# A change to a kernel

A Trainium2 kernel in raw Bass. Each change is traced through the code before it is run; then its result is given, and at the end why.

## The inputs

From the reference program:

~~~python
kernel_name = 'mk_vit_tower_d1_tok_img1024_r4_3bfeac'
~~~

The reference program's inputs, by name, type and shape:

~~~text
x: float32 [16, 4, 128, 256]
L0_tok_w1: float32 [32, 128]
L0_tok_b1: float32 [32]
L0_tok_w2: float32 [512, 32]
L0_tok_b2: float32 [512]
L0_attn_W_qkv: float32 [768, 256]
L0_attn_b_qkv: float32 [768]
L0_attn_W_o: float32 [256, 256]
L0_attn_b_o: float32 [256]
L0_ffn_gate_w: float32 [64, 256]
L0_ffn_gate_bias: float32 [64]
L0_ffn_eg_w: float32 [64, 128, 256]
L0_ffn_eu_w: float32 [64, 128, 256]
L0_ffn_ed_w: float32 [64, 256, 128]
L0_ffn_sg_w: float32 [256, 256]
L0_ffn_su_w: float32 [256, 256]
L0_ffn_sd_w: float32 [256, 256]
~~~

## The kernel

This version passes the check below. Parts that the changes do not touch are left out, as marked.

~~~python
import concourse.bass as bass
from concourse import mybir
from contextlib import ExitStack
F32 = mybir.dt.float32
BF16 = mybir.dt.bfloat16
I32 = mybir.dt.int32
ALU = mybir.AluOpType
ACT = mybir.ActivationFunctionType
AX = mybir.AxisListType.X
SP, PE, POOL = mybir.EngineType.SP, mybir.EngineType.PE, mybir.EngineType.Pool
SCALAR, VECTOR = mybir.EngineType.Activation, mybir.EngineType.DVE
P = 128
NB = 16
NG = 4
D = 256
KT = D // P
TOKENS = NB * P
HID = 32
HEADS, HD = 16, 16
GH = 4
NGRP = HEADS // GH
E, INTER, TOPK = 64, 128, 6
EG, TOPG = 8, 4
EPS = 1e-5
BIG = 3.0e38
# ... lines 26 to 33 stand in the diff
NT = TURNS * U
# ... lines 35 to 46 stand in the diff
def wait(eng, sem, n):
    if not isinstance(n, int) or n > 0:
        eng.wait_ge(sem, n)
# ... lines 50 to 56 stand in the diff
        def psum(name):
            return ctx.enter_context(nc.psum_tensor(name, [P, 512], F32))
        def sem(name):
            return ctx.enter_context(nc.semaphore(name))
        const_sb = sb("const_sb", [P, C_COLS])
        def c(name, rows=P):
            at, n = C_AT[name]
            return const_sb[0:rows, at:at + n]
        ident = c("ident")
        ident_b = sb("ident_b", [P, P], BF16)
        causal_b = sb("causal_b", [P, GH, P], BF16)
# ... lines 68 to 74 stand in the diff
        b2_sb = sb("b2_sb", [P, NG])
        wqkv_sb = sb("wqkv_sb", [P, KT, 3 * D])
        bqkv_sb = sb("bqkv_sb", [P, 6])
        bv_wide = sb("bv_wide", [P, KT, P])
        wo_sb = sb("wo_sb", [P, KT, D])
# ... lines 80 to 92 left out
        h_all = sb("h_all", [P, NB, D])
# ... lines 94 to 100 left out
        kmask = sb("kmask", [P, 2, HEADS, P])
# ... lines 102 to 104 left out
        prob = sb("prob", [P, 2, GH, P])
        probt = sb("probt", [P, 2, GH, P])
        ot_sb = sb("ot_sb", [P, NGRP, P])
# ... lines 108 to 114 stand in the diff
        gmx = sb("gmx", [P, EG + TOPG])
        gmx8 = sb("gmx8", [P, 8])
# ... lines 117 to 119 left out
        top8 = sb("top8", [P, 8])
        topr = sb("topr", [P, E + 2])
# ... lines 122 to 128 stand in the diff
        wraw = sb("wraw", [P, TOPK])
        wjunk = sb("wjunk", [P, TOPK, E])
        slot_ix = sb("slot_ix", [P, 2, TOPK], I32)
# ... lines 132 to 143 stand in the diff
        slot_i = sb("slot_i", [1, NTAB + U], I32)
# ... lines 145 to 163 stand in the diff
        s = {}
        def S(name):
            if name not in s:
                s[name] = sem(name)
            return s[name]
        weights_in = {name: S(f"{name}_in") for name in ("w1", "b1", "w2", "b2", "wqkv", "bqkv", "wo", "bo", "gbias",
# ... lines 170 to 176 stand in the diff
                     "prob_transposed", "probt_ready", "pv_done", "ot_ready", "ot_turned", "c2_chain", "o_ready",
                     "o_transposed", "ont_ready", "bias_added", "proj_done", "ln_chain", "x2_ready",
# ... lines 179 to 200 stand in the diff
                step(b, b % 2)
            with eng.Fori(2, 6) as i:
                for par in range(2):
                    step(2 * i + par, par)
# ... lines 205 to 212 left out
        def tile_loop(eng, engine, step, first, drain):
            for t in range(first, U):
                step(0, t, t, False)
            last = eng.value_load(last_turn[0:1, 0:1], min_val=0, max_val=TURNS - 1)
            with eng.Fori(1, TURNS) as i:
                with eng.If(i < last + 1):
                    for q in range(U):
                        step(i, q, U * i + q, False)
            for q in range(drain):
                step(last + 1, q, U * last + (U + q), True)
            return last
        def loaded(src, engine, most):
            why = "the table's making bounds it for any counts"
            _, vals = nc.values_load_multi_w_load_instructions(src, engines=[engine], min_val=0, max_val=max(most),
# ... lines 227 to 236 stand in the diff
                sp.dma_start(x_sb[:, j, :, :], x[j].rearrange("g c d -> c g d")).then_inc(x_in[j], 16)
                if j == 0:
# ... lines 239 to 242 left out
            sp.dma_start(const_sb[:], const).then_inc(const_in, 16)
# ... lines 244 to 246 left out
            sp.dma_start(bo_sb[:], bo.to_broadcast([P, D])).then_inc(weights_in["bo"], 16)
            for j in range(1, 4):
                sp.dma_start(x_sb[:, 4 * j:4 * j + 4, :, :].rearrange("p b g d -> p (b g) d"),
                             x[4 * j:4 * j + 4].rearrange("b g c d -> c (b g) d")).then_inc(x_in[3 + j], 16)
            sp.dma_start(gbias_sb[:], gbias.to_broadcast([P, E])).then_inc(weights_in["gbias"], 16)
            sp.dma_start(gate_sb[:], gate).then_inc(weights_in["gate"], 16)
# ... lines 253 to 271 stand in the diff
            def load_tile(i, q, t, tail):
                u, uq = t + 1, (q + 1) % U
                at, slot, ex, fresh = loaded(tab_i[0:1, ds(u, 1), :].rearrange("p a b -> p (a b)"), SP,
                                             (SLOTS, RING - 1, E - 1, 1))
# ... lines 276 to 296 stand in the diff
                v, a, d = b + 1, b + 2, b - 3
                if has(v):
                    pool.wait_ge(S("ln1_done"), v + 1)
                    hb = h_all[:, ds(v, 1), :].rearrange("p a d -> p (a d)")
                    nc.gpsimd.tensor_tensor(hb, hb, bo_sb[:], ALU.add).then_inc(S("bias_added"), 1)
                if has(d):
                    pool.wait_ge(S("row_ready"), d + 1)
                    pool.sem_inc(S("pool_step"), 1)
                    for k in range(TOPK):
# ... lines 306 to 312 stand in the diff
                    for m in range(2):
                        nc.gpsimd.tensor_tensor(
                            kmask[:, par, 8 * m:8 * m + 8, :],
                            kt[:, par, m, :].unsqueeze(1).to_broadcast([P, 8, P]),
# ... lines 317 to 333 stand in the diff
            def sum_image(b):
                act.wait_ge(x_in[min(b, 3 + b // 4)], 16)
                if summed[0]:
                    act.wait_ge(S("sum_act"), summed[0])
                summed[0] += 1
                nc.scalar.activation(junk, x_sb[:, b, :, :].rearrange("p g d -> p (g d)"), ACT.Identity,
                                     accum_out=xsum[:, b:b + 1]).then_inc(S("sum_act"), 1)
            def mixing_tanh(part):
                lo, hi = PARTS[part]
                act.wait_ge(S("tok_hid"), 2 * part + 1)
                nc.scalar.activation(gel[:, 3, lo:hi], gel[:, 2, lo:hi], ACT.Tanh, scale=0.7978845608028654).then_inc(
                    S("tok_tanh"), 1)
            def mixing_exp(part):
                lo, hi = PARTS[part]
                act.wait_ge(S("tok_shift"), part + 1)
# ... lines 349 to 354 left out
            def shared_tanh(j):
                for m in range(2):
                    act.wait_ge(S("gu_done"), 4 * j + m + 1)
                    wait(act, S("sh_chain"), 2 * (j - 1) + m + 1)
                    nc.scalar.activation(sth[:, m, :], psG[m][:], ACT.Tanh, scale=0.5).then_inc(S("gu_tanh"), 1)
            def step(b, par):
                a, v, cc, d, q = b + 2, b + 1, b - 1, b - 2, 1 - par
# ... lines 362 to 366 left out
                def exp(img, g):
# ... lines 368 to 370 left out
                    for j in range(GH):
                        last = nc.scalar.activation(prob[:, sp, j, :], psS[sp][:, j * P:(j + 1) * P], ACT.Exp,
                                                    bias=nmax[:, sp, j:j + 1], scale=HD ** -0.5)
                    last.then_inc(S("exp_done"), 1)
                def turn(g):
# ... lines 376 to 439 left out
                if isinstance(b, int) and b == 0:
                    mixing_tanh(1)
# ... lines 442 to 453 stand in the diff
                u = t + 1
                if not tail:
                    act.wait_ge(S("xt_done"), u + 1)
                    wait(act, S("up_done"), u - 1)
                    nc.scalar.copy(xt[:, (q + 1) % 2].rearrange("p a k -> p (a k)"),
                                   psT[(q + 1) % 2][:, 0:D]).then_inc(S("xt_ready"), 1)
                if has(t, 0, NT) and not tail:
                    act.wait_ge(S("up_done"), t + 1)
                    wait(act, S("h_ready"), t - 1)
                    nc.scalar.activation(silu[:, q % 2, :], psS[q % 2][:, 0:INTER], ACT.Silu).then_inc(
                        S("silu_done"), 1)
                if has(t - 1, 0, NT):
                    act.wait_ge(S("h_turned"), t)
# ... lines 467 to 477 stand in the diff
            def link(ins, chain, base, count):
                count[0] += 1
                ins.then_inc(S(chain), 1)
                dve.wait_ge(S(chain), base + count[0])
            def start(chain):
# ... lines 483 to 490 stand in the diff
            nc.vector.memset(nt_f[:, 0:1], 1.0)
            nc.vector.memset(tabf[:, 0:1], -1.0)
# ... lines 493 to 495 left out
            def sum_image(b):
                dve.wait_ge(x_in[min(b, 3 + b // 4)], 16)
                nc.vector.reduce_sum(xsum[:, b:b + 1], x_sb[:, b, :, :].rearrange("p g d -> p (g d)"),
                                     axis=AX).then_inc(S("sum_dve"), 1)
            def lk(ins):
                link(ins, "tok_chain", 0, tok)
            def hidden(part):
                lo, hi = PARTS[part]
                n, at = hi - lo, psC if part else psA
                dve.wait_ge(weights_in["b1"], 16)
                dve.wait_ge(S("tok_h"), part + 1)
# ... lines 507 to 510 left out
                nc.vector.tensor_tensor(g[2], g[0], g[1], ALU.mult).then_inc(S("tok_hid"), 1)
# ... lines 512 to 515 left out
                        nc.vector.tensor_copy(causal_b[:, k, :], c("causal"))
                    nc.vector.tensor_copy(before_b[:], c("before"))
                    nc.vector.tensor_copy(upto_b[:], c("upto", E)).then_inc(S("consts_ready"), 1)
# ... lines 519 to 524 left out
            def weights(part):
                lo, hi = PARTS[part]
                n, at = hi - lo, psC if part else psA
# ... lines 528 to 546 left out
            def image(t, img):
                return t[:, ds(img, 1), :].rearrange("p a d -> p (a d)")
# ... lines 549 to 560 left out
            def root(k, lo, hi, base):
                v, y, r, z = (rs[:, n, lo:hi] for n in range(4))
                dve.wait_ge(S("ln_chain"), base + k)
                def done(ins):
                    ins.then_inc(S("ln_chain"), 1)
# ... lines 566 to 587 left out
            def apply(src, dst, which):
                return nc.vector.tensor_scalar(dst, src, mv[:, which, 0:1], rs[:, 1, which:which + 1],
                                               ALU.subtract, ALU.mult)
# ... lines 591 to 613 left out
            def route(d, q, k):
# ... lines 615 to 625 left out
                def done(ins):
                    ins.then_inc(S("g_chain"), 1)
                if k == 1:
                    done(nc.vector.tensor_reduce(gmx[:, 0:EG], score[:].rearrange("p (g e) -> p g e", g=EG),
                                                 axis=AX, op=ALU.max))
# ... lines 631 to 644 left out
                elif k == 8:
                    nc.vector.tensor_scalar(sel_b[:, q, :], topr[:, 0:E], -BIG, None, ALU.is_equal).then_inc(
                        S("sel_ready"), 1)
                    done(nc.vector.reduce_sum(tsum[:], top8[:, 2:8], axis=AX))
                elif k == 9:
                    done(nc.vector.tensor_scalar(tsum[:], tsum[:], 1e-8, None, ALU.add))
# ... lines 651 to 658 stand in the diff
                if k == 0:
# ... lines 660 to 666 stand in the diff
                    nc.vector.tensor_tensor(key[:], key0[:], sel_b[:, q, :], ALU.mult).then_inc(S("d_chain"), 1)
                elif k == 2:
                    dve.wait_ge(S("d_chain"), 2)
                    nc.vector.max(key8[:], key[:]).then_inc(S("d_chain"), 1)
# ... lines 671 to 677 stand in the diff
                            out=wjunk[:, n, :], in0=key[:], scalar=key8[:, n:n + 1], in1=masked[:, q, 0:E],
# ... lines 679 to 686 stand in the diff
                    nc.vector.scalar_tensor_tensor(out=sth[:, m, :], in0=sth[:, m, :], scalar=1.0, in1=psG[m][:],
                                                   op0=ALU.add, op1=ALU.mult).then_inc(S("sh_mul"), 1)
            def shared_mul(j):
                for m in range(2):
# ... lines 691 to 693 left out
                    nc.vector.scalar_tensor_tensor(out=sht[:, j % 2, m, :], in0=sth[:, m, :], scalar=0.5,
                                                   in1=psU[m][:], op0=ALU.mult, op1=ALU.mult).then_inc(
                        S("sh_chain"), 1)
            def shared_out(j):
                for n in range(4):
                    hb = h_all[:, 4 * j + n, :]
                    dve.wait_ge(S("shared_done"), 4 * j + n + 1)
                    nc.vector.tensor_tensor(hb, hb, psD[n % 2][:, 0:D], ALU.add).then_inc(S("h2_ready"), 1)
            def step(b, par):
                a, v, cc, d, e, q = b + 3, b + 1, b - 1, b - 2, b - 3, 1 - par
# ... lines 704 to 777 left out
                at = ln[0]
                for w in range(lo, hi):
                    dve.wait_ge(S("ln_chain"), at)
                    norm_step(nc.vector.bn_aggr(mv[:, w, :], st[:, w, :]))
                at = ln[0]
# ... lines 783 to 791 left out
                if has(a):
                    dve.wait_ge(S("ln_chain"), at + ROOT + 1)
                    wait(dve, S("xn_transposed"), a - 1)
                    apply(image(h_all, a), xn[:, q, :], 0).then_inc(S("ln1_done"), 1)
# ... lines 796 to 802 stand in the diff
                    shared_gate(0)
                    shared_mul(0)
                if isinstance(b, int) and b == NB + 2:
                    shared_out(0)
            dve.wait_ge(weights_in["bqkv"], 16)
            nc.vector.tensor_copy(bv_wide[:], bqkv_sb[:, 4:6].unsqueeze(2).to_broadcast([P, KT, P])).then_inc(
                S("bv_spread"), 1)
            for n in range(2):
# ... lines 811 to 813 left out
                dve.wait_ge(S("mix_chain"), NG)
                nc.vector.bn_stats(st[:, n, :], image(h_all, n)).then_inc(S("ln_chain"), 1)
# ... lines 816 to 820 left out
            for n in range(2):
                dve.wait_ge(S("ln_chain"), 4 + ROOT + 1)
                apply(image(h_all, n), xn[:, n, :], n).then_inc(S("ln1_done"), 1)
            dve.wait_ge(weights_in["bo"], 16)
            dve.wait_ge(S("bv_projected"), 1)
            nc.vector.tensor_tensor(bo_sb[:], bo_sb[:], psC[:, 0:D], ALU.add).then_inc(S("bias_joined"), 1)
            image_loop(dve, step, -1, NB + 2)
            tn = [0]
# ... lines 829 to 841 stand in the diff
            nc.vector.tensor_scalar(past[:], c("tile", E), cum[:, 0:1], None, ALU.is_ge).then_inc(S("t_rows"), 1)
            dve.wait_ge(S("t_past"), 1)
# ... lines 844 to 854 stand in the diff
            lt(nc.vector.tensor_copy(tabf[:, 1:NTAB + 1], rank))
            nc.vector.tensor_single_scalar(tab_i[:, :, 1], rank_i[:], RING - 1, ALU.bitwise_and)
            lt(nc.vector.tensor_single_scalar(slot_i[:, 2:NTAB + 2], rank_i[:], RING - 1, ALU.bitwise_and))
            nc.vector.tensor_tensor(tab_i[:, :, 3], tabf[:, 1:NTAB + 1], tabf[:, 0:NTAB],
                                    ALU.not_equal).then_inc(S("tab_ready"), 1)
            lt(nc.vector.tensor_scalar(live[:], psX[0:1, 0:NTAB:U][:, 0:TURNS + 1], float(E), None, ALU.is_lt))
            lt(nc.vector.reduce_sum(live[:, 0:1], live[:, 0:TURNS], axis=AX))
            nc.vector.tensor_scalar(last_turn[:], live[:, 0:1], -1.0, None, ALU.add).then_inc(S("tab_ready"), 1)
            nc.vector.tensor_copy(turn_slots[:, :, 0:U],
                                  slot_i[:, 0:(TURNS + 1) * U].rearrange("p (t u) -> p t u", u=U))
# ... lines 865 to 874 stand in the diff
                shared_mul(j)
                shared_out(j)
# ... lines 877 to 910 stand in the diff
                return nc.tensor.matmul(*a, **k)
            def both(dst, lhs, rhs):
                for k in range(KT):
                    last = mm(dst, lhs(k), rhs(k), start=k == 0, stop=k == KT - 1)
                return last
            def mixing_in(part):
                lo, hi = PARTS[part]
                n, at = hi - lo, psC if part else psA
# ... lines 919 to 921 left out
                mm(at[0:HID, 0:n], w1_sb[:], xsum[:, lo:hi], start=True, stop=True).then_inc(S("tok_h"), 1)
            def mixing_out(part):
                lo, hi = PARTS[part]
                n, at = hi - lo, psC if part else psA
                pe.wait_ge(weights_in["w2"], 16)
                pe.wait_ge(S("tok_hid"), 2 * part + 2)
                for g in range(NG):
                    last = mm(at[:, g * n:(g + 1) * n], w2_sb[:, g, :], gel[:, 4, lo:hi], start=True, stop=True)
                last.then_inc(S("tok_w"), 1)
# ... lines 931 to 953 left out
            FIRST_CHUNK = {(NB, 1): 0, (NB, 3): 1, (NB + 1, 1): 2, (NB + 1, 2): 3, (NB + 2, 1): 4}
            def shared_between(b, k):
                part = FIRST_CHUNK.get((b, k)) if isinstance(b, int) else None
# ... lines 957 to 960 left out
            def step(b, par):
                a, v, cc, d, e, q = b + 2, b + 1, b - 1, b - 2, b - 3, 1 - par
# ... lines 963 to 975 left out
                def turn(g):
# ... lines 977 to 979 left out
                    for j in range(GH):
                        last = nc.tensor.transpose(psT[sp][:, j * P:(j + 1) * P], prob[:, sp, j, :], ident)
                    last.then_inc(S("prob_transposed"), 1)
                def pv(g):
# ... lines 984 to 988 left out
                    for j in range(GH):
                        last = mm(psO[32 * j:32 * j + 32, g * P:(g + 1) * P], vaug[:, par, GH * g + j, :],
                                  probt[:, sp, j, :], start=True, stop=True)
                    last.then_inc(S("pv_done"), 1)
                def two(dst, src, done):
                    for k in range(KT):
                        last = nc.tensor.transpose(dst[:, k * P:(k + 1) * P], src[:, k * P:(k + 1) * P], ident)
                    last.then_inc(S(done), 1)
                def project(which):
                    for m in which:
                        last = both(psA[:, m * P:(m + 1) * P], lambda k: wqkv_sb[:, k, m * P:(m + 1) * P],
                                    lambda k: xnt[:, par, k, :])
                    last.then_inc(S("qk_done"), 1)
                if has(b):
                    turn(0)
# ... lines 1004 to 1010 stand in the diff
                    for g in range(NGRP):
                        last = nc.tensor.transpose(psX[:, g * P:(g + 1) * P], ot_sb[:, g, :], ident)
                    last.then_inc(S("ot_turned"), 1)
# ... lines 1014 to 1020 left out
                if has(b):
                    turn(1)
                    scores(b, 3, par)
                shared_between(b, 0)
# ... lines 1025 to 1031 stand in the diff
                    two(psA, xn[:, par, :], "xn_transposed")
                if has(cc):
                    pe.wait_ge(S("o_ready"), cc + 1)
# ... lines 1035 to 1043 left out
                if has(d):
                    pe.wait_ge(S("x2t_ready"), 2 * d + 2)
                    both(psX[:, 0:E], lambda k: x2t[:, k, :], lambda k: gate_sb[:, k, :]).then_inc(
# ... lines 1047 to 1049 left out
                if has(cc):
                    pe.wait_ge(S("ont_ready"), cc + 1)
                    wait(pe, S("x2_ready"), cc)
                    both(psC[:, D:2 * D], lambda k: ont[:, k, :], lambda k: wo_sb[:, k, :]).then_inc(
# ... lines 1054 to 1069 left out
                    project((0, 1))
                if isinstance(b, int) and b == 0:
# ... lines 1072 to 1091 stand in the diff
                        shared_down(j)
# ... lines 1093 to 1099 stand in the diff
                u = t + 1
                if not tail:
                    uq = (q + 1) % U
                    pe.wait_ge(xt_in[uq], 16 * (i + (q + 1) // U) + 16)
                    wait(pe, S("xt_ready"), u - 1)
                    for k in range(KT):
                        last = nc.tensor.transpose(psT[uq % 2][:, k * P:(k + 1) * P],
                                                   xring[:, uq, k * P:(k + 1) * P], ident)
                    last.then_inc(S("xt_done"), 1)
# ... lines 1109 to 1111 left out
                if has(t, 0, NT) and not tail:
                    pe.wait_ge(S("xt_ready"), t + 1)
                    pe.wait_ge(w_in[q], 16 * i + 16)
                    wait(pe, S("h_ready"), t - 1)
                    both(psS[q % 2][:, 0:2 * INTER], lambda k: xt[:, q % 2, k, :],
                         lambda k: wring[:, ds(slots[q + 2], 1), k * 2 * INTER:(k + 1) * 2 * INTER]).then_inc(
# ... lines 1118 to 1123 left out
                    nc.tensor.transpose(ps[4 + vq][:, 0:P], hm[:, vq, :], ident).then_inc(S("h_turned"), 1)
                v = t - 2
                if has(v, 0, NT):
                    vq = q % 2
                    pe.wait_ge(S("ht_ready"), v + 1)
                    wait(pe, S("y_ready"), v - 1)
                    mm(ps[6 + vq][:, 0:D], ht[:, vq, :], wring[:, ds(slots[q], 1), KT * 2 * INTER:WCOLS],
                       start=True, stop=True).then_inc(S("down_done"), 1)
# ... lines 1132 to 1134 left out
def kernel(x, L0_tok_w1, L0_tok_b1, L0_tok_w2, L0_tok_b2, L0_attn_W_qkv, L0_attn_b_qkv, L0_attn_W_o, L0_attn_b_o,
# ... lines 1136 to 1144 left out
    def put(name, v):
        at, n = C_AT[name]
        const[:, at:at + n] = v
    p = np.arange(P)
    put("ident", np.eye(P))
# ... lines 1150 to 1164 stand in the diff
    bqkv = np.asarray(L0_attn_b_qkv)
    arrays = dict(
        x=np.asarray(x), w1t=np.ascontiguousarray(np.asarray(L0_tok_w1).T), b1=np.asarray(L0_tok_b1)[:, None],
        w2t=np.ascontiguousarray(np.asarray(L0_tok_w2).reshape(P, NG, HID).transpose(2, 1, 0)),
# ... lines 1169 to 1181 left out
~~~

## The check

Each version is built for the chip and then run in the instruction-level simulator with its race detector on. The run must end, and the outputs must be finite and agree with the reference within bounds. A version can fail by a data race, a semaphore race, a deadlock, NaN or inf, wrong values, a read of memory that it has not written, or a refusal by the build. The simulator fills memory that was never written with NaN and refuses most reads of bytes that still belong to an earlier tile. The race detector takes semaphore waits and drains, with what follows from them, as order. Queue order serves between TensorE's matmuls and transposes, except in the row-tile case below; on another engine it does not order a compute instruction's write after an earlier compute instruction's read, whatever the distance. It also counts as data races, when nothing orders them, two engines on one PSUM bank and 32-partition quadrant, reads included; two matmuls from different row tiles of one tiling mode into one bank and quadrant; and two Pool instructions in which different Q7 cores both read or both write the same 16 partitions, the cores being counted from each operand's start partition. A wait on an engine's compute instruction covers its earlier compute instructions. Most reads of SBUF or PSUM bytes last written under another tensor's name are refused, padding included.

## Change 1, to the kernel above

~~~diff
--- before.py
+++ after.py
@@ -26,8 +26,8 @@
 NEG = -1.0e30
 REGION = TOKENS + P
 SLOTS = E * REGION
-ROW = D + 2 * TOPK + 1
-W_AT, S_AT, ID_AT = D, D + TOPK, D + 2 * TOPK
+ROW = D + 2
+W_AT, TO_AT = D, D + 1
 NTILES = (TOKENS * TOPK - E) // P + E
 U = 12
 TURNS = -(-NTILES // U)
@@ -35,12 +35,13 @@
 SLOTS_AT = -(-(U + 2) // 4) * 4
 NTAB = NT + 2
 RING = 8
-NACC = 3
+NY = 4
+NFIN = 10
 WCOLS = KT * 2 * INTER + D
 _at = 0
 C_AT = {}
-for _name, _n in (("ident", P), ("causal", P), ("before", P), ("head", 8), ("ebase", E), ("ids", NB),
-                  ("pad", ROW), ("upto", E), ("tile", NTAB), ("part", 1)):
+for _name, _n in (("ident", P), ("causal", P), ("before", P), ("head", 8), ("ebase", E),
+                  ("dest", NB * TOPK), ("pad", ROW), ("upto", E), ("tile", NTAB)):
     C_AT[_name] = (_at, _n)
     _at += _n
 C_COLS = _at
@@ -50,7 +51,7 @@
 def build(nc, x, w1t, b1, w2t, b2, wqkv, bqkv, wo, bo, gate, gbias, sgu, sd, wexp, const, out):
     ds = bass.ds
     slots_dram = nc.dram_tensor("slot_rows", (SLOTS + P, ROW), F32, kind="Internal").ap()
-    acc_dram = [nc.dram_tensor(f"acc{a}", (TOKENS + P, D), F32, kind="Internal").ap() for a in range(NACC)]
+    y_dram = nc.dram_tensor("y_rows", (P + TOKENS * TOPK, D), F32, kind="Internal").ap()
     with ExitStack() as ctx:
         def sb(name, shape, dt=F32):
             return ctx.enter_context(nc.sbuf_tensor(name, shape, dt))
@@ -68,7 +69,6 @@
         before_b = sb("before_b", [P, P], BF16)
         ones_b = sb("ones_b", [P, P], BF16)
         upto_b = sb("upto_b", [E, E], BF16)
-        ones_f = sb("ones_f", [P, P])
         w1_sb = sb("w1_sb", [P, HID])
         b1_sb = sb("b1_sb", [HID, 1])
         w2_sb = sb("w2_sb", [HID, NG, P])
@@ -108,7 +108,7 @@
         rden = sb("rden", [P, HEADS])
         o_sb = sb("o_sb", [P, D])
         ont = sb("ont", [P, KT, P])
-        row = sb("row", [P, 2, ROW])
+        row = sb("row", [P, 2, TOPK, ROW])
         x2t = sb("x2t", [P, KT, P])
         gth = sb("gth", [P, E])
         score = sb("score", [P, E])
@@ -122,7 +122,7 @@
         tsum = sb("tsum", [P, 1])
         tinv = sb("tinv", [P, 2])
         sel_b = sb("sel_b", [P, 2, E], BF16)
-        selsum = sb("selsum", [P, E], BF16)
+        selsum = sb("selsum", [P, E + 1], BF16)
         key0 = sb("key0", [P, E])
         key = sb("key", [P, E])
         key8 = sb("key8", [P, 8])
@@ -132,12 +132,13 @@
         late = x_sb[:, :, 2:4, :].rearrange("p b g d -> p b (g d)")
         sth, sht = late[:, 0:2, :], late[:, 2:6, :].rearrange("p (t m) n -> p t m n", t=2)
         cnt_i = sb("cnt_i", [E, 2], I32)
-        nt_f = sb("nt_f", [E, 3])
+        n_f = sb("n_f", [E, 1])
+        n_first = sb("n_first", [1, 1])
+        nt_f = sb("nt_f", [E, 4])
         nt_b = sb("nt_b", [E, 1], BF16)
         cum = sb("cum", [E, 1])
         past = sb("past", [E, NTAB])
-        pad_ix = sb("pad_ix", [1, E], I32)
-        tab = sb("tab", [1, 4, NTAB])
+        tab = sb("tab", [1, 5, NTAB])
         tabf = sb("tabf", [1, NTAB + 1])
         tab_i = sb("tab_i", [1, NTAB, 4], I32)
         rank_i = sb("rank_i", [1, NTAB], I32)
@@ -145,19 +146,15 @@
         turn_slots = sb("turn_slots", [1, TURNS + 1, SLOTS_AT], I32)
         live = sb("live", [1, TURNS + 1])
         last_turn = sb("last_turn", [1, 1], I32)
-        myslot = sb("myslot", [P, NTAB])
         wring = sb("wring", [P, RING, WCOLS])
         free = kmask[:].rearrange("p t h k -> p (t h k)")
         xring = free[:, 0:U * ROW].rearrange("p (r n) -> p r n", n=ROW)
-        y = free[:, U * ROW:U * ROW + NACC * D].rearrange("p (a n) -> p a n", n=D)
+        y = sb("y", [P, NY, D])
         spare = wring[:].rearrange("p r n -> p (r n)")
-        junk, zeros = spare[:, 0:NG * D], spare[:, NG * D:NG * D + 1024]
+        junk = spare[:, 0:NG * D]
         flat = x_sb[:].rearrange("p b g d -> p (b g d)")
         xt = prob[:, :, 0:KT, :]
         silu, hm, ht = probt[:, :, 0, :], probt[:, :, 1, :], probt[:, :, 2, :]
-        wtile = sb("wtile", [P, U, 1])
-        token_ix = sb("token_ix", [P, U, 1], I32)
-        wtj = sb("wtj", [P, U, TOPK])
         ps = [psum(f"ps{i}") for i in range(8)]
         psS, psT, psO, psA, psX, psC = ps[0:2], ps[2:4], ps[4], ps[5], ps[6], ps[7]
         psG, psU, psD = ps[0:2], ps[2:4], ps[4:6]
@@ -170,7 +167,7 @@
                                                          "gate", "sgu", "sd")}
         const_in = S("const_in")
         x_in = [S(f"x_in{i}") for i in range(7)]
-        for name in ("consts_ready", "zeros_ready", "sum_act", "sum_dve", "tok_chain", "tok_hid", "tok_tanh",
+        for name in ("consts_ready", "sum_act", "sum_dve", "tok_chain", "tok_hid", "tok_tanh",
                      "tok_h", "bv_spread", "bv_projected", "bias_joined", "tok_w", "tok_shift", "tok_exp",
                      "mix_chain", "ln1_done", "xn_transposed", "xnt_ready", "qk_done", "q_ready", "k_ready",
                      "kmask_ready", "v_done", "v_ready", "scores_done", "max_done", "nmax_ready", "exp_done",
@@ -179,22 +176,19 @@
                      "x2_transposed", "x2t_ready", "gate_done", "gate_tanh", "g_chain", "score_read", "sel_ready",
                      "pos_done", "key_read", "d_chain", "pool_step", "gu_done", "gu_tanh", "sh_chain", "sh_mul",
                      "shared_done", "h2_ready", "row_ready", "t_chain", "t_count", "t_cum", "t_past", "t_rows",
-                     "t_rowf", "t_bcast", "tab_ready", "pad_ready", "myslot_ready", "xt_done", "xt_ready",
-                     "up_done", "silu_done", "h_ready", "h_turned", "ht_ready", "down_done", "wt_done", "y_ready",
-                     "fin_chain", "fin_ready"):
+                     "tab_ready", "xt_done", "xt_ready",
+                     "up_done", "silu_done", "h_ready", "h_turned", "ht_ready", "down_done", "y_ready",
+                     "fin_sum", "fin_ready"):
             S(name)
         scattered = [S(f"scattered{i}") for i in range(2)]
-        acc_zero = S("acc_zero")
-        padded = [S(f"padded{k}") for k in range(2)]
+        padded = S("padded")
         w_in = [S(f"w_in{q}") for q in range(U)]
         xt_in = [S(f"xt_in{q}") for q in range(U)]
-        added = [S(f"added{a}") for a in range(NACC)]
+        y_out = [S(f"y_out{a}") for a in range(NY)]
         stored = S("stored")
-        FIN = 2
-        CH = FIN * D
-        fin_in = [S(f"fin_in{j}") for j in range(NB // FIN)]
-        NCH = TOKENS * D // P // CH
-        fin_sb = flat[:, 0:NACC * TOKENS * D // P].rearrange("p (i a n) -> p i a n", a=NACC, n=CH)
+        fin_in = [S(f"fin_in{j}") for j in range(NFIN)]
+        fin_sb = flat[:, 0:NFIN * TOPK * D].rearrange("p (i k n) -> p i k n", k=TOPK, n=D)
+        fin_sum = sb("fin_sum", [P, 2, D])
         block = ctx.enter_context(nc.Block())
         def image_loop(eng, step, first, last):
             for b in range(first, 4):
@@ -227,10 +221,6 @@
                                                                skip_runtime_bounds_check_because=why)
             return [nc.s_assert_within(v, 0, m, skip_runtime_bounds_check_because=why)
                     for v, m in zip(vals, most)]
-        SP_PADS = 36
-        def pad_rows(eng, engine, e):
-            for at in loaded(pad_ix[0:1, e:e + 4], engine, (SLOTS - P,) * 4):
-                eng.dma_start(slots_dram[ds(at, P), :], c("pad")).then_inc(padded[engine == SCALAR], 16)
         @block.sync
         def _(sp):
             for j in range(4):
@@ -253,19 +243,10 @@
             sp.dma_start(sgu_sb[:], sgu).then_inc(weights_in["sgu"], 16)
             sp.dma_start(sd_sb[:], sd).then_inc(weights_in["sd"], 16)
             sp.wait_ge(const_in, 16)
-            sp.wait_ge(S("zeros_ready"), 1)
-            for a in range(NACC):
-                for j in range(4):
-                    sp.dma_start(acc_dram[a][j * 512:(j + 1) * 512, :].rearrange("(p n) d -> p (n d)", p=P),
-                                 zeros).then_inc(acc_zero, 16)
-                sp.dma_start(acc_dram[a][TOKENS:TOKENS + P, :], zeros[:, 0:D]).then_inc(acc_zero, 16)
-            sp.dma_start(slots_dram[SLOTS:SLOTS + P, :], c("pad")).then_inc(acc_zero, 16)
-            sp.wait_ge(S("pad_ready"), 1)
-            for e in range(0, SP_PADS, 4):
-                pad_rows(sp, SP, e)
-            sp.wait_ge(padded[0], 16 * SP_PADS)
-            sp.wait_ge(padded[1], 16 * (E - SP_PADS))
-            sp.wait_ge(acc_zero, 16 * (NACC * 5 + 1))
+            sp.dma_start(slots_dram[0:SLOTS, :].rearrange("(e r) n -> r e n", e=E)[0:P],
+                         c("pad").unsqueeze(1).to_broadcast([P, E, ROW])).then_inc(padded, 16)
+            sp.dma_start(slots_dram[SLOTS:SLOTS + P, :], c("pad")).then_inc(padded, 16)
+            sp.wait_ge(padded, 32)
             for par in range(2):
                 sp.wait_ge(scattered[par], 16 * TOPK * NB // 2)
             sp.wait_ge(S("tab_ready"), TABLES)
@@ -276,21 +257,20 @@
                 wait(sp, S("down_done"), u - RING + 1)
                 sp.dma_start(wring[:, ds(slot, 1), :], wexp[ds(ex, 1)].rearrange("a p d -> p a d"),
                              cond=fresh).then_inc(w_in[uq], 16)
-                wait(sp, S("wt_done"), u - U + 1)
+                wait(sp, S("y_ready"), u - U + 1)
                 sp.dma_start(xring[:, uq, :], slots_dram[ds(at, P), :]).then_inc(xt_in[uq], 16)
             last = tile_loop(sp, SP, load_tile, -1, 0)
             sp.wait_ge(xt_in[0], 16 * last + 32)
             sp.wait_ge(w_in[0], 16 * last + 32)
-            for a in range(NACC):
-                sp.wait_ge(added[a], 16 * (U // NACC) * last + 16 * (U // NACC))
-            for j in range(NCH):
-                for a in range(NACC):
-                    sp.dma_start(fin_sb[:, j, a, :].rearrange("p (n d) -> p n d", d=D),
-                                 acc_dram[a][j * FIN * P:(j + 1) * FIN * P, :].rearrange(
-                                     "(n p) d -> p n d", p=P)).then_inc(fin_in[j], 16)
+            for a in range(NY):
+                sp.wait_ge(y_out[a], 16 * (U // NY) * last + 16 * (U // NY))
+            for b in range(NB):
+                wait(sp, S("fin_sum"), b - NFIN + 1)
+                sp.dma_start(fin_sb[:, b % NFIN, :, :].rearrange("p k d -> p (k d)"),
+                             y_dram[P + b * P * TOPK:P + (b + 1) * P * TOPK, :].rearrange(
+                                 "(p k) d -> p (k d)", k=TOPK)).then_inc(fin_in[b % NFIN], 16)
         @block.gpsimd
         def _(pool):
-            nc.gpsimd.memset(zeros, 0.0).then_inc(S("zeros_ready"), 1)
             pool.wait_ge(const_in, 16)
             pool.wait_ge(S("bias_joined"), 1)
             def step(b, par):
@@ -306,7 +286,7 @@
                         nc.gpsimd.indirect_dma_start(
                             out=slots_dram,
                             out_offset=bass.IndirectOffsetOnAxis(ap=slot_ix[:, 1 - par, k:k + 1], axis=0),
-                            in_=row[:, 1 - par, :], in_offset=None).then_inc(scattered[1 - par], 16)
+                            in_=row[:, 1 - par, k, :], in_offset=None).then_inc(scattered[1 - par], 16)
                 if has(a):
                     pool.wait_ge(S("k_ready"), 2 * a + 2)
                     wait(pool, S("scores_done"), NGRP * (a - 1))
@@ -317,17 +297,22 @@
                             c("head").unsqueeze(2).to_broadcast([P, 8, P]), ALU.mult).then_inc(S("kmask_ready"), 1)
             image_loop(pool, step, -2, NB + 2)
             pool.wait_ge(S("tab_ready"), TABLES)
-            def add_tile(i, q, t, tail):
-                a = q % NACC
-                turn = U // NACC * i + q // NACC
+            def scatter_tile(i, q, t, tail):
+                a = q % NY
+                turn = U // NY * i + q // NY
                 pool.wait_ge(S("y_ready"), t + 1)
-                wait(pool, added[a], 16 * turn)
+                wait(pool, y_out[a], 16 * turn)
                 pool.sem_inc(S("pool_step"), 1)
                 nc.gpsimd.indirect_dma_start(
-                    out=acc_dram[a],
-                    out_offset=bass.IndirectOffsetOnAxis(ap=token_ix[:, q, :], axis=0),
-                    in_=y[:, a, :], in_offset=None, compute_op=ALU.add).then_inc(added[a], 16)
-            tile_loop(pool, POOL, add_tile, 0, 0)
+                    out=y_dram,
+                    out_offset=bass.IndirectOffsetOnAxis(ap=xring[:, q, TO_AT:TO_AT + 1].bitcast(I32), axis=0),
+                    in_=y[:, a, :], in_offset=None).then_inc(y_out[a], 16)
+            tile_loop(pool, POOL, scatter_tile, 0, 0)
+            for b in range(NB):
+                pool.wait_ge(S("fin_sum"), b + 1)
+                pool.wait_ge(S("h2_ready"), b + 1)
+                nc.gpsimd.tensor_tensor(h_all[:, b, :], h_all[:, b, :], fin_sum[:, b % 2, :], ALU.add).then_inc(
+                    S("fin_ready"), 1)
         @block.scalar
         def _(act):
             summed = [0]
@@ -442,12 +427,8 @@
                 if isinstance(b, int) and b == NB + 1:
                     shared_tanh(0)
             image_loop(act, step, -2, NB + 1)
-            act.wait_ge(S("pad_ready"), 1)
-            for e in range(SP_PADS, E, 4):
-                pad_rows(act, SCALAR, e)
-                if e in (E - 24, E - 16):
-                    shared_tanh(1 if e == E - 24 else 2)
-            shared_tanh(3)
+            for j in range(1, 4):
+                shared_tanh(j)
             act.wait_ge(S("tab_ready"), TABLES)
             nc.scalar.activation(silu[:, 0, :], silu[:, 1, :], ACT.Silu)
             def tile_step(i, q, t, tail):
@@ -467,11 +448,10 @@
                     wait(act, S("down_done"), t - 2)
                     nc.scalar.copy(ht[:, (q + 1) % 2, :], ps[4 + (q + 1) % 2][:, 0:P]).then_inc(S("ht_ready"), 1)
             tile_loop(act, SCALAR, tile_step, -1, 1)
-            for j in range(NCH):
-                act.wait_ge(S("fin_ready"), j + 1)
-                act.dma_start(out[j * FIN * P:(j + 1) * FIN * P, :].rearrange("(n p) d -> p n d", p=P),
-                              fin_sb[:, j, 0, :].rearrange("p (n d) -> p n d", d=D)).then_inc(stored, 16)
-            act.wait_ge(stored, 16 * NCH)
+            for b in range(NB):
+                act.wait_ge(S("fin_ready"), b + 1)
+                act.dma_start(out[b * P:(b + 1) * P, :], h_all[:, b, :]).then_inc(stored, 16)
+            act.wait_ge(stored, 16 * NB)
         @block.vector
         def _(dve):
             tok = [0]
@@ -483,8 +463,8 @@
                 dve.sem_clear(S(chain))
                 return [0]
             nc.vector.memset(ones_b[:], 1.0)
-            nc.vector.memset(ones_f[:], 1.0)
-            nc.vector.memset(selsum[:], 0.0)
+            nc.vector.memset(selsum[:, 0:E], 0.0)
+            nc.vector.memset(selsum[:, E:E + 1], 512.0)
             nc.vector.memset(gmx[:, EG:], BIG)
             nc.vector.memset(masked[:, :, E:], BIG)
             nc.vector.memset(vaug[:, :, :, HD + 1:], 0.0)
@@ -651,8 +631,10 @@
                 elif k == 10:
                     done(nc.vector.reciprocal(tinv[:, q:q + 1], tsum[:]))
                 elif k == 11:
-                    done(nc.vector.tensor_copy(row[:, q, ID_AT:ID_AT + 1].bitcast(I32),
-                                               c("ids")[:, ds(d, 1)].bitcast(I32)))
+                    at = C_AT["dest"][0]
+                    done(nc.vector.tensor_copy(
+                        row[:, q, :, TO_AT:TO_AT + 1].rearrange("p k o -> p (k o)").bitcast(I32),
+                        const_sb[:, ds(at + TOPK * d, TOPK)].bitcast(I32)))
                 elif k == ROUTE:
                     pass
             def place(d, q, k):
@@ -660,7 +642,7 @@
                     dve.sem_clear(S("d_chain"))
                     dve.wait_ge(S("pos_done"), d + 1)
                     nc.vector.tensor_tensor(key0[:], psC[:, 0:E], c("ebase"), ALU.add).then_inc(S("key_read"), 1)
-                    nc.vector.tensor_tensor(selsum[:], selsum[:], sel_b[:, q, :], ALU.add).then_inc(
+                    nc.vector.tensor_tensor(selsum[:, 0:E], selsum[:, 0:E], sel_b[:, q, :], ALU.add).then_inc(
                         S("d_chain"), 1)
                 elif k == 1:
                     dve.wait_ge(S("key_read"), d + 1)
@@ -671,7 +653,6 @@
                 elif k == 3:
                     dve.wait_ge(S("d_chain"), 3)
                     nc.vector.tensor_scalar(slot_ix[:, q, :], key8[:, 0:TOPK], 1.0, None, ALU.subtract)
-                    nc.vector.tensor_scalar(row[:, q, S_AT:S_AT + TOPK], key8[:, 0:TOPK], 1.0, None, ALU.subtract)
                 elif k == 4:
                     for n in range(TOPK):
                         nc.vector.scalar_tensor_tensor(
@@ -679,8 +660,8 @@
                             op0=ALU.is_equal, op1=ALU.mult, accum_out=wraw[:, n:n + 1]).then_inc(S("d_chain"), 1)
                 elif k == 5:
                     dve.wait_ge(S("d_chain"), 3 + TOPK)
-                    nc.vector.tensor_scalar(row[:, q, W_AT:W_AT + TOPK], wraw[:], tinv[:, q:q + 1], None,
-                                            ALU.mult).then_inc(S("row_ready"), 1)
+                    nc.vector.tensor_scalar(row[:, q, :, W_AT:W_AT + 1].rearrange("p k o -> p (k o)"), wraw[:],
+                                            tinv[:, q:q + 1], None, ALU.mult).then_inc(S("row_ready"), 1)
             def shared_gate(j):
                 for m in range(2):
                     dve.wait_ge(S("gu_tanh"), 2 * j + m + 1)
@@ -796,7 +777,7 @@
                 if has(cc):
                     dve.wait_ge(S("ln_chain"), at + ROOT + 1)
                     wait(dve, scattered[q], 8 * TOPK * (cc - q))
-                    apply(image(h_all, cc), row[:, q, 0:D], 1).then_inc(S("x2_ready"), 1)
+                    apply(image(h_all, cc).unsqueeze(1).to_broadcast([P, TOPK, D]), row[:, q, :, 0:D], 1).then_inc(S("x2_ready"), 1)
                 if isinstance(b, int) and b == 0:
                     gelu(1)
                 if isinstance(b, int) and b == NB + 1:
@@ -829,13 +810,13 @@
             def lt(ins):
                 link(ins, "t_chain", 0, tn)
             dve.wait_ge(S("t_count"), 1)
+            nc.vector.tensor_copy(n_f[:], psX[0:E, 0:1])
+            nc.vector.tensor_copy(n_first[:], psX[0:1, E:E + 1])
             lt(nc.vector.tensor_scalar(cnt_i[:, 0:1], psX[0:E, 0:1], float(P - 1), None, ALU.add))
             lt(nc.vector.tensor_single_scalar(cnt_i[:, 1:2], cnt_i[:, 0:1], 7, ALU.arith_shift_right))
             lt(nc.vector.tensor_copy(nt_f[:, 1:2], cnt_i[:, 1:2]))
             nc.vector.tensor_scalar(nt_f[:, 2:3], nt_f[:, 1:2], 0.0, None, ALU.is_gt)
-            lt(nc.vector.scalar_tensor_tensor(out=tab[:, 0, 0:E], in0=psX[0:1, E:2 * E], scalar=-1.0,
-                                              in1=c("ebase", 1), op0=ALU.add, op1=ALU.add))
-            nc.vector.tensor_copy(pad_ix[:], tab[:, 0, 0:E]).then_inc(S("pad_ready"), 1)
+            nc.vector.tensor_tensor(nt_f[:, 3:4], psX[0:E, 1:2], n_f[:], ALU.subtract)
             nc.vector.tensor_copy(nt_b[:], nt_f[:, 1:2]).then_inc(S("t_rows"), 1)
             dve.wait_ge(S("t_cum"), 1)
             lt(nc.vector.tensor_copy(cum[:], psX[0:E, 0:1]))
@@ -844,11 +825,11 @@
             ex, before, rank = (psX[0:1, k * NTAB:(k + 1) * NTAB] for k in range(3))
             lt(nc.vector.tensor_tensor(tab[:, 1, :], c("tile", 1), before, ALU.subtract))
             lt(nc.vector.tensor_scalar(tab[:, 1, :], tab[:, 1, :], float(P), None, ALU.mult))
-            lt(nc.vector.scalar_tensor_tensor(out=tab[:, 2, :], in0=ex, scalar=float(REGION), in1=tab[:, 1, :],
+            lt(nc.vector.scalar_tensor_tensor(out=tab[:, 4, :], in0=psC[0:1, 0:NTAB], scalar=n_first[:, 0:1],
+                                              in1=tab[:, 1, :], op0=ALU.add, op1=ALU.subtract))
+            lt(nc.vector.scalar_tensor_tensor(out=tab[:, 2, :], in0=ex, scalar=float(REGION), in1=tab[:, 4, :],
                                               op0=ALU.mult, op1=ALU.add))
-            nc.vector.tensor_scalar(tab[:, 3, :], tab[:, 2, :], float(SLOTS), None, ALU.min).then_inc(
-                S("t_rowf"), 1)
-            dve.wait_ge(S("t_rowf"), 1)
+            lt(nc.vector.tensor_scalar(tab[:, 3, :], tab[:, 2, :], float(SLOTS), None, ALU.min))
             nc.vector.tensor_copy(tab_i[:, :, 0], tab[:, 3, :]).then_inc(S("tab_ready"), 1)
             nc.vector.tensor_scalar(tab_i[:, :, 2], ex, float(E - 1), None, ALU.min).then_inc(S("tab_ready"), 1)
             lt(nc.vector.tensor_copy(rank_i[:], rank))
@@ -865,10 +846,6 @@
             nc.vector.tensor_copy(turn_slots[:, 0:TURNS, U:U + 2],
                                   slot_i[:, U:(TURNS + 1) * U].rearrange("p (t u) -> p t u", u=U)[:, :, 0:2]
                                   ).then_inc(S("tab_ready"), 1)
-            dve.wait_ge(S("t_bcast"), 1)
-            nc.vector.tensor_scalar(myslot[:], psC[:, 0:NTAB], c("part"), None, ALU.add).then_inc(
-                S("myslot_ready"), 1)
-            dve.wait_ge(S("myslot_ready"), 1)
             dve.wait_ge(S("tab_ready"), TABLES)
             for j in range(1, 4):
                 shared_gate(j)
@@ -877,34 +854,24 @@
             def tile_step(i, q, t, tail):
                 if not tail:
                     dve.wait_ge(xt_in[q], 16 * i + 16)
-                    wait(dve, S("y_ready"), t - U + 1)
-                    nc.vector.tensor_copy(token_ix[:, q, :], xring[:, q, ID_AT:ID_AT + 1].bitcast(I32))
-                    nc.vector.scalar_tensor_tensor(
-                        out=wtj[:, q, :], in0=xring[:, q, S_AT:S_AT + TOPK], scalar=myslot[:, ds(t, 1)],
-                        in1=xring[:, q, W_AT:W_AT + TOPK], op0=ALU.is_equal, op1=ALU.mult,
-                        accum_out=wtile[:, q, :]).then_inc(S("wt_done"), 1)
                     dve.wait_ge(S("silu_done"), t + 1)
                     wait(dve, S("h_turned"), t - 1)
                     nc.vector.tensor_tensor(hm[:, q % 2, :], silu[:, q % 2, :], psS[q % 2][:, INTER:2 * INTER],
                                             ALU.mult).then_inc(S("h_ready"), 1)
-                v, a = t - 2, (q - 2) % NACC
+                v, a = t - 2, (q - 2) % NY
                 if has(v, 0, NT):
                     dve.wait_ge(S("down_done"), t - 1)
-                    dve.wait_ge(S("wt_done"), t - 1)
-                    turn = U // NACC * i + (q - 2) // NACC
-                    wait(dve, added[a], 16 * turn)
-                    nc.vector.tensor_scalar(y[:, a, :], ps[6 + q % 2][:, 0:D], wtile[:, (q - 2) % U, :], None,
+                    turn = U // NY * i + (q - 2) // NY
+                    wait(dve, y_out[a], 16 * turn)
+                    nc.vector.tensor_scalar(y[:, a, :], ps[6 + q % 2][:, 0:D],
+                                            xring[:, (q - 2) % U, W_AT:W_AT + 1], None,
                                             ALU.mult).then_inc(S("y_ready"), 1)
             tile_loop(dve, VECTOR, tile_step, 0, 2)
-            for j in range(NCH):
-                dve.wait_ge(fin_in[j], 16 * NACC)
-                f = [fin_sb[:, j, a, :] for a in range(NACC)]
-                rest = h_all[:, FIN * j:FIN * j + FIN, :].rearrange("p b d -> p (b d)")
-                dve.wait_ge(S("h2_ready"), FIN * (j + 1))
-                nc.vector.tensor_tensor(f[0], f[0], f[1], ALU.add).then_inc(S("fin_chain"), 1)
-                nc.vector.tensor_tensor(f[2], f[2], rest, ALU.add).then_inc(S("fin_chain"), 1)
-                dve.wait_ge(S("fin_chain"), 2 * j + 2)
-                nc.vector.tensor_tensor(f[0], f[0], f[2], ALU.add).then_inc(S("fin_ready"), 1)
+            for b in range(NB):
+                dve.wait_ge(fin_in[b % NFIN], 16 * (b // NFIN) + 16)
+                wait(dve, S("fin_ready"), b - 1)
+                nc.vector.tensor_reduce(fin_sum[:, b % 2, :], fin_sb[:, b % NFIN, :, :].rearrange("p k d -> p d k"),
+                                        axis=AX, op=ALU.add).then_inc(S("fin_sum"), 1)
         @block.tensor
         def _(pe):
             def mm(*a, **k):
@@ -1004,7 +971,7 @@
                 if has(e):
                     pe.wait_ge(S("sel_ready"), e + 1)
                     mm(psC[:, 0:E], before_b[:], sel_b[:, q, :], start=True, stop=False)
-                    mm(psC[:, 0:E], ones_b[:], selsum[:], start=False, stop=True).then_inc(S("pos_done"), 1)
+                    mm(psC[:, 0:E], ones_b[:], selsum[:, 0:E], start=False, stop=True).then_inc(S("pos_done"), 1)
                 if has(cc):
                     pe.wait_ge(S("ot_ready"), cc + 1)
                     wait(pe, S("gate_tanh"), cc - 1)
@@ -1025,7 +992,7 @@
                 if has(d):
                     pe.wait_ge(S("x2_ready"), d + 1)
                     wait(pe, S("o_ready"), cc + 1 if not isinstance(cc, int) else min(cc + 1, NB))
-                    two(psX, row[:, par, :], "x2_transposed")
+                    two(psX, row[:, par, 0, :], "x2_transposed")
                 if has(a):
                     pe.wait_ge(S("ln1_done"), a + 1)
                     wait(pe, S("v_ready"), a)
@@ -1072,20 +1039,19 @@
                     mixing_out(1)
             image_loop(pe, step, -2, NB + 2)
             pe.wait_ge(S("row_ready"), NB)
-            mm(psX[0:E, 0:1], selsum[:], ones_b[:, 0:1], start=True, stop=True)
-            mm(psX[0:1, E:2 * E], ones_b[:, 0:1], selsum[:], start=True, stop=True).then_inc(S("t_count"), 1)
+            mm(psX[0:E, 0:1], selsum[:, 0:E], ones_b[:, 0:1], start=True, stop=True)
+            mm(psX[0:E, 1:2], selsum[:, 1:E + 1], ones_b[:, 0:1], start=True, stop=True)
+            mm(psX[0:1, E:2 * E], ones_b[:, 0:1], selsum[:, 0:E], start=True, stop=True).then_inc(S("t_count"), 1)
             shared_up(1, 0)
             pe.wait_ge(S("t_rows"), 1)
             mm(psX[0:E, 0:1], upto_b[:], nt_b[:], start=True, stop=True).then_inc(S("t_cum"), 1)
             shared_up(1, 1)
             pe.wait_ge(S("t_rows"), 2)
             for k in range(3):
-                last = mm(psX[0:1, k * NTAB:(k + 1) * NTAB], nt_f[:, k:k + 1], past[:], start=True, stop=True)
-            last.then_inc(S("t_past"), 1)
+                mm(psX[0:1, k * NTAB:(k + 1) * NTAB], nt_f[:, k:k + 1], past[:], start=True, stop=True)
+            mm(psC[0:1, 0:NTAB], nt_f[:, 3:4], past[:], start=True, stop=True).then_inc(S("t_past"), 1)
             shared_up(1, 2)
             shared_up(1, 3)
-            pe.wait_ge(S("t_rowf"), 1)
-            mm(psC[:, 0:NTAB], ones_f[0:1, :], tab[:, 3, :], start=True, stop=True).then_inc(S("t_bcast"), 1)
             for j in range(1, 4):
                 for m in range(4):
                     if m == 2:
@@ -1093,7 +1059,6 @@
                     if j < 3:
                         shared_up(j + 1, m)
             pe.wait_ge(S("tab_ready"), TABLES)
-            pe.wait_ge(S("myslot_ready"), 1)
             pe.wait_ge(S("h2_ready"), 16)
             slots = []
             def tile_step(i, q, t, tail):
@@ -1150,15 +1115,14 @@
     put("causal", np.where(p[None, :] > p[:, None], NEG, 0.0))
     put("before", p[:, None] < p[None, :])
     put("head", p[:, None] // HD == np.arange(8)[None, :])
-    put("ebase", np.arange(E)[None, :] * REGION + 1)
-    put("ids", (np.arange(NB)[None, :] * P + p[:, None]).astype(np.int32).view(np.float32))
+    put("ebase", np.arange(E)[None, :] * REGION + P + 1)
+    at = (np.arange(NB)[None, :, None] * P + p[:, None, None]) * TOPK + np.arange(TOPK)
     pad = np.zeros((P, ROW), np.float32)
-    pad[:, S_AT:S_AT + TOPK] = -1.0
-    pad[:, ID_AT] = (TOKENS + p).astype(np.int32).view(np.float32)
+    pad[:, TO_AT] = p.astype(np.int32).view(np.float32)
     put("pad", pad)
+    put("dest", (P + at).astype(np.int32).reshape(P, NB * TOPK).view(np.float32))
     put("upto", p[:, None] <= np.arange(E)[None, :])
     put("tile", np.arange(NTAB)[None, :])
-    put("part", p[:, None])
     eg, eu, ed = (np.asarray(w) for w in (L0_ffn_eg_w, L0_ffn_eu_w, L0_ffn_ed_w))
     up = np.stack([eg, eu], 1).reshape(E, 2 * INTER, KT, P).transpose(0, 3, 2, 1).reshape(E, P, KT * 2 * INTER)
     wexp = np.ascontiguousarray(np.concatenate([up, ed.transpose(0, 2, 1)], 2))
~~~

### Trace

1. Hunks in order.
 - Constants: ROW=258 (W_AT=256, TO_AT=257), NY=4, NFIN=10, `dest` replaces `ids`, and `part` is dropped.
 - DRAM: `y_dram` replaces three accumulators.
 - SBUF: `row` becomes [P,2,6,258], `selsum` gains column E, `n_f`, `n_first` and `fin_sum` are new, `y` becomes its own tensor, and `token_ix`, `wtile`, `wtj`, `myslot` and `ones_f` go.
 - Semaphores: `y_out[4]`, `fin_in[10]`, `fin_sum` and one `padded`; `wt_done`, `added`, `t_rowf`, `t_bcast` and others go.
 - SP: fixed padding in two DMAs, `xring` reload now waits on `y_ready`, final load from `y_dram`.
 - Pool: scatter per tile with indices from `xring`, then final adds.
 - ACT: pad work removed, stores from `h_all`.
 - DVE: route, place, table, tile and final steps rewritten.
 - PE: two extra small matmuls, the broadcast matmul removed.
 - Host: constants follow.

2. Slot geometry. `ebase` is e*2176+129, so after the subtraction of 1 an expert's first row is e*2176+128, and pads fill rows 0..127 of each region. The address is ex*2176 + n - 128k. With n=200, k=0 reads rows 200..327, which are the last 128 real rows; k=1 reads 72..199, of which 72..127 are pads. Every real row is read once. For n=128, k=0 reads 128..255. The geometry is right.

3. Does the dead-tile value work? `memset(selsum[:, E:E + 1], 512.0)` times 128 partitions gives 65536 for expert 64. The telescoped sum of `nt_f[:, 3]` plus `n_first` is then 65536. With NTILES=159, TURNS=14, NT=168 and NTAB=170, the largest k*128 is below 21760, so the row exceeds SLOTS=139264 and the `min` sends it there. All integers are below 2^24.

4. Table ordering. `n_f` and `n_first` precede three `lt` links, so `nt_f[:, 3:4]` reads a finished `n_f`. `nt_b` increments `t_rows` after all these psX reads, and PE waits on it before rewriting psX. `psC[0:1, 0:NTAB]` is written after `t_rows` reaches 2, later than DVE's last `key0` read; its own increment `t_past` stands before DVE reads it. Each DVE instruction has one PSUM tensor input. The five `tab_ready` increments are unchanged in number.

5. Padding against scatters: pads write offsets 0..127 of a region and the tail block; scatters write offsets 128 and up. They are disjoint. SP waits `padded` at 32 and both `scattered` before loading, so tile loads see landed rows. The descriptors number about 512 per engine, below 65,535.

6. `row` reuse: `wait(dve, scattered[q], 8 * TOPK * (cc - q))` gives 96 for cc=2, which is the six scatters of image 0. The broadcast writes six copies; `row_ready` at k=5 follows the weights and, by earlier chain links, the destinations.

7. Space: `row` adds about 10 KiB, `y` 4 KiB and `fin_sum` 2 KiB; small tables fall away. Several allocations are left out, so the total cannot be formed. `fin_sb` needs 15360 of the 16384 floats of `x_sb`, and `xring` 3096 of 4096 in `kmask`.

8. The `y` buffers. For q=0 of turn i, v=12i-2, a=2, turn=3i-1: DVE waits `y_out[2]` at 16*(3i-1), all earlier uses. At v=4 it waits 16, which is the scatter of tile 0. That guards `y[:, a, :]`.

9. Who now reads `xring`? PE transposes it, DVE reads column W_AT, and Pool reads column TO_AT as the scatter's offsets: `ap=xring[:, q, TO_AT:TO_AT + 1].bitcast(I32)`. Before, offsets came from `token_ix`, rewritten by DVE for tile 12 only after DVE had passed y(9), which waits on the adds of tile 6 and hence, on the same accumulator's count, tile 0. The copy is gone.

10. What holds the reload of that slot? For u=12 SP runs `wait(sp, S("y_ready"), u - U + 1)`, a wait for 1, then loads `xring[:, 0]`. Pool's scatter of tile 0 starts with `pool.wait_ge(S("y_ready"), t + 1)`, also a wait for 1. Both are released by the same DVE instruction; neither waits on the other. The direct wait is therefore insufficient, and only a longer chain could order them.

11. Is there a longer chain? SP also waits `down_done` at u-RING+1 = 5, so down(4) is complete. PE before down(4) waited `y_ready` at 3, so y(2) is complete. DVE's y(2) waited `y_out[2]` at 16*turn with turn=0, which is no wait. PE had also turned h(5), which needs DVE step 5; that step comes after y(2) of step 4 and adds nothing. So no `y_out` count at all stands behind SP's load of tile 12.

12. A middle trip: u=t+12 knows down(t+4), y(t+2), and through it the scatter of t-2. The scatter of tile t is two tiles later. SP itself waits on `y_out` only after the whole loop. The gap persists through all turns, and the overwritten 4-byte column is part of the 258-column load, so the bytes do overlap. The Pool index read and the SP write of the same SBUF bytes are unordered. If the load lands first, tile 0's outputs would go to tile 12's rows.

13. Trash rows: pads name `y_dram` rows 0..127 by partition, so they are distinct within one DMA. Tiles t and t+1 use different `y_out` semaphores and can both be in flight; two partial tiles both write row 127. The Trainium skill's DMA page says DMAs through one engine are not ordered, so this is a second unordered pair, though on bytes that nobody reads.

14. Final sums: each `fin_in` count is 16*(b//10)+16; SP for b=10 waits `fin_sum` 1 before reusing slot 0. DVE waits `fin_ready` b-1 before rewriting a `fin_sum` half. Pool waits `fin_sum` and `h2_ready`, and ACT stores after `fin_ready`. This part is sound, with no cyclic wait.

15. Weighing: geometry, tables and tail hold. The tile loop lets SP refill an `xring` slot while Pool's scatter still owes a read of its destination column; no printed wait orders them on any schedule with more than 12 tiles, and 64 experts with 12288 rows need at least 96. The trash-row overlap is a second unordered pair. Expected first failure: a data race.

Verdict before the run: it fails with a data race (chance of passing: 7 in 100).

### Result

The version failed with a data race.

~~~text
RaceCondition: Single-core race (core 0)
WRITE(kmask) without proper synchronization with prior op READ(kmask) that updates y_out0 to 16, but this WRITE only waited on y_out0 >= 0. The current op is SDMA packets on HWDGE queue of SP (qSPDynamicHW) engines 0,1,2,3,4,5,6,7,8,9,10,11,12,13,14,15 (#36 on engine 0).
Prior Instruction I-1370 :  PL DMACopy out=[dt.float32@y_rows_set:[[256, 12416], [1, 256]]] in=[dt.float32@y_set:[[1024, 128], [1, 256]], dt.int32@kmask_set+257:[[4096, 128], [1, 1]], R[Pool_last_index_1368]] queue=qPoolDynamic mode=Copy oob_is_err=True cce_op=AluOpType.bypass single_packet=False ant_dge_precooked=False  update:S[y_out0]+=16
Current Instruction I-487 :  SP DMACopy out=[dt.float32@kmask_set:[[4096, 128], [1, 258]], R64[SP_bcreg0_lo:SP_bcreg0_hi]] in=[dt.float32@slot_rows_set:R[SP_tmp_485][[258, 128], [1, 258]], R64[SP_bcreg0_lo:SP_bcreg0_hi]] queue=qSPDynamicHW mode=Copy oob_is_err=True cce_op=AluOpType.bypass single_packet=False ant_dge_precooked=True  update:S[xt_in0]+=16
~~~

## Trying a fix

Steps 10 to 12 found it: I-1370 reads `kmask_set+257` as scatter offsets, while I-487 reloads that slot having waited `y_out0 >= 0`. SP must await tile u-U's full scatter count. Step 13's trash-row overlap needs each scatter ordered behind its predecessor.

~~~diff
--- before.py
+++ after.py
@@ -259,4 +259,6 @@
                              cond=fresh).then_inc(w_in[uq], 16)
                 wait(sp, S("y_ready"), u - U + 1)
+                turn = U // NY * (i + (q + 1) // U - 1) + uq // NY
+                wait(sp, y_out[uq % NY], 16 * turn + 16)
                 sp.dma_start(xring[:, uq, :], slots_dram[ds(at, P), :]).then_inc(xt_in[uq], 16)
             last = tile_loop(sp, SP, load_tile, -1, 0)
@@ -300,7 +302,7 @@
             def scatter_tile(i, q, t, tail):
                 a = q % NY
-                turn = U // NY * i + q // NY
+                turn = U // NY * i + (q - 1) // NY + 1
                 pool.wait_ge(S("y_ready"), t + 1)
-                wait(pool, y_out[a], 16 * turn)
+                wait(pool, y_out[(q - 1) % NY], 16 * turn)
                 pool.sem_inc(S("pool_step"), 1)
                 nc.gpsimd.indirect_dma_start(
~~~

Tile 12 now waits for `y_out[0]` at 16 and tile 23 for `y_out[3]` at 48, so each offset read ends before its reload. Each scatter waits for the preceding one, so trash rows are written in order and increments stay serial. The first twelve loads get counts of at most zero, hence no wait. No cycle appears. The final phase, never reached so far, is the main remaining risk. Chance of passing: 80 in 100.

The patched version passed the check.

The run confirms that the SP wait and the serialised scatters together pass; the patched version was not run on a chip. The SP wait cures the reported race. The Pool hunk orders more than needed: scatters of full tiles to disjoint rows wait as well, so the overlap of up to four scatters is given up. Since no run tested either hunk alone, the need for the second is not proven. SP's older `y_ready` wait is now redundant.

## Why change 1 failed

The rule: a wait on the event that releases a DMA does not order anything after that DMA's reads; its full completion count does. It rests on the race report and on the Trainium skill's DMA page, by which only the full 16 shows that a DMA has finished.

Before the change, DVE copied the id into `token_ix` before incrementing `wt_done`, and SP's reload waited on `wt_done`. The scatter never read `xring`.

Outputs on a chip could be wrong too: offsets read after the reload would send tile 0's outputs to tile 12's rows (not run).

The trace in hindsight. The trace's verdict was right. Steps 9 to 12 decided it, and the passing run bears them out. Step 7 could not total the space because allocations are left out; the build accepted both versions, so that doubt is settled. Step 6 leans partly on chain links that are not printed.

Step 13's overlap on the trash rows holds by the printed code, but no message reported it. The patched version orders those writes, so its pass does not show whether the check would have refused them. The final phase of step 14 was reached only in the patched version, and it held.

To carry over. When a change drops a staging copy and lets an asynchronous DMA take its offsets straight from a ring slot, check that the slot's reload waits, directly or through a chain of waits, for that DMA's completion. A wait on the event that merely lets the DMA start does not hold the slot.
